# A change to a kernel

A Trainium2 kernel in raw Bass. Each change is traced through the code before it is run; then its result is given, and at the end why.

## The inputs

The reference program's inputs, by name, type and shape:

~~~text
L0_attn_x: float32 [4, 256, 256]
L0_attn_Wq: float32 [256, 256]
L0_attn_bq: float32 [256]
L0_attn_Wk: float32 [256, 256]
L0_attn_bk: float32 [256]
L0_attn_Wv: float32 [256, 256]
L0_attn_bv: float32 [256]
L0_attn_Wo: float32 [256, 256]
L0_attn_bo: float32 [256]
L0_ffn_router_weight: float32 [64, 256]
L0_ffn_gate_up_proj: float32 [64, 256, 192]
L0_ffn_down_proj: float32 [64, 96, 256]
L0_c: float32 [4, 256]
L0_wmod: float32 [256, 1536]
~~~

## The kernel

This version passes the check below. Parts that the changes do not touch are left out, as marked.

~~~python
import concourse.bass as bass
# ... lines 2 to 8 stand in the diff
    B, S, H = x.shape
    P = 128
    TPB = S // P
    HC = H // P
    NH = 16
    D = H // NH
    E, _, GU = gate_up.shape
    I = GU // 2
    K = 8
    CAP = 128
    TOK = B * S
    SLOTS = E * CAP
    ROW = H + 4
# ... lines 22 to 27 stand in the diff
    EARLY = 32
    GRP = 8
    SCALE = 1.0 / float(D) ** 0.5
    EPS = 1e-5
    FAR = -3.0e38
    BIGSLOT = 2 * SLOTS
    slot_rows = nc.dram_tensor("slot_rows", [SLOTS, ROW], FP32, kind="Internal").ap()
    sums = [nc.dram_tensor(f"sum{a}", [ACCROWS, H], FP32, kind="Internal").ap() for a in range(NACC)]
    mod_dram = nc.dram_tensor("mod_rows", [B, 2 * H], FP32, kind="Internal").ap()
    ctx = ExitStack()
    with ctx:
        def sb(name, shape, dt=FP32):
            return ctx.enter_context(nc.sbuf_tensor(name, shape, dt))
        def sem(name):
            return ctx.enter_context(nc.semaphore(name))
        arena = sb("arena", [P, E * EW])
        x_sb = sb("x_sb", [P, B * TPB, H])
        gbB = sb("gbB", [P, B, H])
        rows = sb("rows", [P, TPB, ROW])
        cst = sb("cst", [P, 4 * P + NH + E])
        ident = cst[:, 0:P]
        tok = sb("tok", [P, B * TPB + 1], I32)
        router_sb = sb("router_sb", [P, HC, E])
# ... lines 51 to 57 stand in the diff
                n = 1
                for d in shape:
                    n *= d
                w = n * (2 if dt in (BF16, FP16) else 4) // 4
                v = whole[0:parts, cur[0]:cur[0] + w]
                cur[0] += w
                assert cur[0] <= limit
                v = v if dt == FP32 else v.bitcast(dt)
# ... lines 66 to 69 left out
            return take
        ffn = region(stage, 0, stage.shape[1])
        xe = ffn([NXE, ROW])
        xeT = ffn([2, HC * CAP])
        tanhg = ffn([2, I])
        hid0 = ffn([2, I])
        hid = ffn([2, I])
        hidT = ffn([2, CAP], parts=I)
# ... lines 78 to 83 stand in the diff
        v_aug = scratch([TPB, NH, 32])
        qT = scratch([NH // 2, S], FP16)
        att_sb = scratch([2, 512])
        att_tok = scratch([TPB, H])
        attT = scratch([HC, S])
        rope2 = scratch([2 * H])
        wo_sb = scratch([HC, H])
        gaB = scratch([B, H])
# ... lines 92 to 104 left out
        before = region(arena, EARLY * EW, EARLY * EW + 2 * 4 * SC)
        wmod_sb = before([HC, 6 * H])
        at = EARLY * EW + 2 * 4 * SC + TPB * NH * 32
        before = region(arena, at, at + NH * S // 4)
        bias_p = before([3, P], BF16, parts=4 * H // P)
        at += NH * S // 4
        before = region(arena, at, at + 8 * H)
        bias_f = before([2, P], parts=4 * H // P)
# ... lines 113 to 120 stand in the diff
        rows2 = early([TPB, ROW])
        slot_idx2 = early([TPB, K], U32)
        ident16 = early([P], FP16)
        identb = early([P], BF16)
        maskb = early([P], BF16)
        maskTb = early([P], BF16)
        prefixb = early([P], BF16)
        onesb = sb("onesb", [P, P], BF16)[:, :]
# ... lines 129 to 131 left out
        condT = sb("condT", [P, 4, HC, B])
        modT = sb("modT", [P, 4, B])
        modT2 = sb("modT2", [P, 4, B])
        stats = sb("stats", [P, B * TPB, 6])
        mv1 = sb("mv1", [P, B * TPB, 2])
        neg_mean = sb("neg_mean", [P, B * TPB])
        dump = h2T
        rs1 = sb("rs1", [P, 4, B * TPB])
        mv2 = sb("mv2", [P, TPB, 2])
        rs2 = sb("rs2", [P, 4, TPB])
        rmax = sb("rmax", [P, TPB, NH])
# ... lines 143 to 145 left out
        rden = sb("rden", [P, TPB, NH])
        logit = early([TPB, E])
        logit_rep = early([TPB, E])
        top8 = sb("top8", [P, TPB, K])
        exp8 = sb("exp8", [P, TPB, K])
        sum8 = sb("sum8", [P, TPB])
        sel = early([TPB, E], BF16)
        seen = early([TPB + 1, E], BF16)
        code = early([2, TPB, E])
        code8 = sb("code8", [P, TPB, K])
        slot_idx = sb("slot_idx", [P, TPB, K], U32)
        bank = [ctx.enter_context(nc.psum_tensor(f"bank{i}", [P, 512], FP32)) for i in range(8)]
# ... lines 158 to 171 left out
        s_lw = [sem(f"late_experts_loaded{n}") for n in range(3)]
# ... lines 173 to 227 left out
        p_log = sem("logits_in_bank")
        v_top = sem("top8_ready")
        a_sum = sem("sum8_ready")
        v_sel = sem("picks_ready")
        p_cum = sem("ranks_in_bank")
        v_ones = sem("ones_ready")
        v_rank = sem("ranks_bank_free")
        v_slot = sem("slots_ready")
# ... lines 236 to 241 stand in the diff
        p_xeT = sem("xeT_in_bank")
        a_xeT = sem("xeT_ready")
        p_gu = sem("gate_up_in_bank")
        a_tg = sem("tanh_gate_ready")
        a_w = sem("gate_weight_ready")
        v_hid = sem("hidden_ready")
        p_hidT = sem("hiddenT_in_bank")
        a_hidT = sem("hiddenT_ready")
# ... lines 250 to 259 left out
        sum_ld = [[sem(f"sums_loaded{a}_{b}") for b in range(B)] for a in range(NACC)]
# ... lines 261 to 275 left out
        fold_order = sorted(range(NACC), key=lambda a: max(e for e in range(ADDED) if sum_of(e) == a))
        whole = fold_order[0]
# ... lines 278 to 285 left out
        def own_rows(b):
            return isinstance(b, int) and b == B - 2
        def rows_of(b):
            return rows2 if own_rows(b) else rows
        def slots_of(b):
            return slot_idx2 if own_rows(b) else slot_idx
        def wait_rows_free(eng, b):
            eng.wait_ge(g_free, (1, 2, 1, 3)[b] if isinstance(b, int) else b + 1)
        r2 = rope2.rearrange("p (t h) -> p t h", t=TPB)
        def rope_part(t, n):
            return (rope1[:, t, n * H:(n + 1) * H].rearrange("p (h o d) -> p h o d", h=NH, o=1)
                    .broadcast_to([P, NH, 2, D]))
# ... lines 298 to 300 left out
            def link(ins):
                n[0] += 1
                ins.then_inc(chain, 1)
                eng.wait_ge(chain, n[0])
# ... lines 305 to 309 left out
        def _(sp):
            wm = wmod.rearrange("(k p) n -> p k n", p=P)
            xr = x.rearrange("b (t p) h -> p (b t) h", p=P)
            sp.dma_start(x_sb[:, 0:TPB, :], xr[:, 0:TPB, :]).then_inc(s_x0, 16)
            sp.dma_start(condT[:, 0, :, :], cond).then_inc(s_ct, 16)
            sp.dma_start(wmod_sb[:, :, 0:2 * H], wm[:, :, 0:2 * H]).then_inc(s_m0, 16)
            sp.dma_start(bias_f[:, 0, :], bias).then_inc(s_bias, 16)
            sp.dma_start(cst[:, :], consts).then_inc(s_c, 16)
            sp.dma_start(wqkv_sb, wqkvT.rearrange("(k p) n -> p k n", p=P)).then_inc(s_w, 16)
            sp.dma_start(rope_sb[:, :, :, :], rope.rearrange("(t p) a d -> p t a d", p=P)).then_inc(s_rt, 16)
            sp.dma_start(tok[:, :], token_ids).then_inc(s_rt, 16)
            sp.dma_start(x_sb[:, TPB:, :], xr[:, TPB:, :]).then_inc(s_x, 16)
            sp.wait_ge(g_bias, 1)
            for third in range(3):
                sp.dma_start(bias3[third:third + 1, :].rearrange("c (k n) -> c k n", n=P),
                             bias_p[:, third, :]).then_inc(s_b3, 16)
            sp.dma_start(wmod_sb[:, :, 2 * H:], wm[:, :, 2 * H:]).then_inc(s_m, 16)
            sp.dma_start(wo_sb, woT.rearrange("(k p) n -> p k n", p=P)).then_inc(s_w2, 16)
            sp.dma_start(router_sb[:, :, :], routerT.rearrange("(k p) n -> p k n", p=P)).then_inc(s_w2, 16)
            def load_experts(e0, n, s):
                some = bass.ds(e0, n)
                for k in range(HC):
                    sp.dma_start(expert_w[:, some, k * (GU + 1):k * (GU + 1) + GU],
                                 gate_up[some, k * P:(k + 1) * P, :].rearrange("e p f -> p e f")).then_inc(s, 16)
                sp.dma_start(expert_w[0:I, some, HC * (GU + 1):EW],
                             down[some, :, :].rearrange("e i h -> i e h")).then_inc(s, 16)
            sp.wait_ge(s_zero, 1)
            def fill_slots(n):
                sp.dma_start(slot_rows[n * 1024:(n + 1) * 1024, :].rearrange("(e c) r -> c e r", c=CAP),
                             zero_row[:, None, :].broadcast_to([P, 8, ROW])).then_inc(s_fill, 16)
            for n in range(2):
                fill_slots(n)
            sp.wait_ge(a_mod, 1)
            sp.dma_start(mod_dram.rearrange("b (n p) -> (b n) p", p=P), mod_rows[:, :]).then_inc(s_md, 16)
            sp.wait_ge(s_md, 16)
            sp.dma_start(gaB, mod_dram[None, :, H:2 * H].broadcast_to([P, B, H])).then_inc(s_mb, 16)
            sp.dma_start(gbB[:, :, :], mod_dram[None, :, 0:H].broadcast_to([P, B, H])).then_inc(s_mb, 16)
            for n in range(2, 8):
                fill_slots(n)
            for a in range(NACC):
                sp.dma_start(sums[a].rearrange("(n p) h -> p n h", p=P),
                             zero_row[:, None, 0:H].broadcast_to([P, ACCROWS // P, H])).then_inc(s_fill, 16)
            for e0 in range(0, EARLY, GRP):
                load_experts(e0, GRP, s_ew)
            load_experts(EARLY + ANYTIME, E - EARLY - ANYTIME, s_ew)
# ... lines 355 to 364 stand in the diff
                    sp.wait_ge(v_meta, e - GRP + 1)
# ... lines 366 to 371 stand in the diff
                    load_slots(i, j, False)
            with sp.Fori(1, 6) as i:
                load_eight(i)
            sp.dma_start(token_sb, token_row.broadcast_to([P, TOK])).then_inc(s_tr, 16)
            with sp.Fori(6, E // GRP) as i:
                load_eight(i)
            for a in fold_order:
                sp.wait_ge(added[a], 16 * adds_before(ADDED, a))
                for b in range(B):
                    sp.dma_start(part[:, a, b, :, :],
                                 sums[a][b * S:(b + 1) * S, :].rearrange("(t p) h -> p t h", p=P)
                                 ).then_inc(sum_ld[a][b], 16)
            for b in range(B):
                sp.wait_ge(v_out, b + 1)
                sp.dma_start(out[b].rearrange("(t p) h -> p t h", p=P), x_sb[:, bass.ts(b, TPB), :]).then_inc(s_out, 16)
            sp.wait_ge(s_out, 16 * B)
        @block.gpsimd
        def _(pool):
# ... lines 390 to 399 left out
            nc.gpsimd.tensor_copy(zero_row[:, H + 2:H + 3].bitcast(I32), tok[:, B * TPB:B * TPB + 1]).then_inc(s_zero, 1)
            def fresh_rows(b):
                r = rows_of(b)
                nc.gpsimd.memset(r[:, :, H + 3:H + 4], 0.0)
                return nc.gpsimd.tensor_copy(r[:, :, H + 2:H + 3].bitcast(I32),
                                             tok[:, TPB * b:TPB * (b + 1)].rearrange("p (t o) -> p t o", o=1))
# ... lines 406 to 408 left out
            nc.gpsimd.memset(kz[:, :, :].bitcast(FP32), 0.0)
            pool.wait_ge(s_c, 16)
            nc.gpsimd.tensor_copy(ident16, ident)
# ... lines 412 to 414 left out
            nc.gpsimd.tensor_copy(identb, ident)
# ... lines 416 to 418 left out
            nc.gpsimd.tensor_copy(pickb[:, :, :], cst[:, 4 * P:4 * P + NH, None].broadcast_to([P, NH, P])).then_inc(g_csts, 1)
# ... lines 420 to 476 left out
            def scatter(b):
                src, idx = rows_of(b), slots_of(b)
                wait_rows_free(pool, b)
                pool.wait_ge(a_rows, b + 1)
                if b < B - 2:
                    pool.wait_ge(v_slot, TPB * (b + 1))
                    nc.gpsimd.tensor_copy(sent_idx[:, b, :, :], idx[:, :, :])
                    nc.gpsimd.tensor_copy(sent[:, b, :, :], src[:, :, :]).then_inc(g_sent, 1)
                    pool.wait_ge(g_sent, b + 1)
                    src, idx = sent[:, b, :, :], sent_idx[:, b, :, :]
                for t in range(TPB):
                    if b == B - 1:
                        pool.wait_ge(a_rows, B + t)
                    pool.wait_ge(v_slot, TPB * b + t + 1)
                    for k in range(K):
                        if b < B - 2:
                            beside(b, K * t + k)
                        elif b == B - 2:
# ... lines 495 to 506 stand in the diff
                pool.wait_ge(v_ye, e + 1)
                where = bass.IndirectOffsetOnAxis(ap=meta[:, 2, e:e + 1].bitcast(U32), axis=0)
                if adds_before(e, a):
                    pool.wait_ge(added[a], 16 * adds_before(e, a))
                    pool.indirect_dma_start(sums[a], where, ye_ring[e % RING], None, bounds_check=ACCROWS - 1,
                                            oob_is_err=True, compute_op=ALU.add).then_inc(added[a], 16)
                else:
                    pool.indirect_dma_start(sums[a], where, ye_ring[e % RING], None, bounds_check=ACCROWS - 1,
                                            oob_is_err=True).then_inc(added[a], 16)
# ... lines 516 to 518 left out
        def _(act):
# ... lines 520 to 538 left out
            def softmax(b, it):
                n = 0
                for g in range(4):
                    if g >= 2:
                        act.wait_ge(p_pv, 4 * b + g - 1)
                    for part in range(3):
                        act.wait_ge(p_s2, 12 * b + n + 1)
                        dst = probT[:, g % 2, part * 512:(part + 1) * 512]
                        nc.scalar.activation(dst, bank[4 + n % 3][:, :], ACT.Exp, scale=SCALE).then_inc(a_exp, 1)
# ... lines 548 to 558 left out
            def k_copy(it, t):
                act.wait_ge(p_qkT, 4 * it + 2 * t + 2)
                src = bank16[(0, 3)[t]].rearrange("p (g q) -> p g q", q=P)
                for half in range(2):
                    r = slice(64 * half, 64 * half + 64)
                    nc.scalar.activation(kz[r, half::2, t * P:(t + 1) * P], src[r, :, :], ACT.Copy).then_inc(a_kT, 1)
# ... lines 565 to 577 left out
            def h2_copy(b, ts, n, alt):
                act.wait_ge(p_h2T, n)
                q = slice(ts[0] * P, (ts[-1] + 1) * P)
                for k in range(HC):
                    src = back_bank("h2T", alt)[:, k * S:(k + 1) * S]
                    nc.scalar.activation(h2T[:, k, q], src[:, q], ACT.Identity, bias=modT2[:, k, bass.ds(b, 1)],
                                         scale=modT2[:, HC + k, bass.ds(b, 1)]).then_inc(a_h2T, 1)
            def rows_copy(b, ts, n, alt):
                act.wait_ge(p_rows, n)
                wait_rows_free(act, b)
                src = back_bank("h2T", alt)[:, :].rearrange("p (t h) -> p t h", t=TPB)
                nc.scalar.activation(rows_of(b)[:, tiles(ts), 0:H], src[:, tiles(ts), :], ACT.Copy).then_inc(a_rows, 1)
# ... lines 590 to 597 left out
            def statistics(n0, n1):
# ... lines 599 to 601 left out
                link(nc.scalar.activation(neg_mean[:, n0:n1], mv1[:, n0:n1, 0], ACT.Copy, scale=-1.0 / float(H) ** 0.5))
                for n in range(n0, n1):
                    last = nc.scalar.activation(dump[:, n % TPB, :], x_sb[:, n, :], ACT.Square, scale=1.0 / float(H) ** 0.5,
# ... lines 605 to 659 left out
            def expert_steps(i, j, first, last):
                s = GRP * i + j
                if not last:
                    act.wait_ge(p_xeT, s + 1)
                    if not (first and j < 2):
                        act.wait_ge(p_gu, s - 1)
                    nc.scalar.activation(xeT[:, j % 2, :], bank[j % 2][:, 0:HC * CAP], ACT.Copy).then_inc(a_xeT, 1)
                if not (first and j < 1) and not (last and j > 0):
                    q = (j - 1) % GRP
                    act.wait_ge(p_gu, s)
                    act.wait_ge(v_meta, s)
                    if not (first and j < 3):
                        act.wait_ge(v_hid, s - 2)
                    nc.scalar.activation(tanhg[:, q % 2, :], bank[2 + q % 2][:, 0:I], ACT.Tanh, scale=0.5).then_inc(a_tg, 1)
                    if not first:
                        act.wait_ge(v_ye, s - GRP + (j == 0))
                    nc.scalar.activation(gatew[:, q:q + 1], bank[2 + q % 2][:, GU:GU + 1], ACT.Exp,
                                         bias=meta[:, 0, bass.ds(s - 1, 1)]).then_inc(a_w, 1)
                if not (first and j < 2) and not (last and j > 1):
                    q = (j - 2) % GRP
                    act.wait_ge(p_hidT, s - 1)
                    if not (first and j < 4):
                        act.wait_ge(p_ye, s - 3)
                    nc.scalar.activation(hidT[:, q % 2, :], bank[4 + q % 2][0:I, 0:CAP], ACT.Copy).then_inc(a_hidT, 1)
# ... lines 684 to 706 left out
        def _(pe):
            mm = nc.tensor.matmul
            def keep_warm(n, idle=bank[0]):
                for _ in range(n):
                    mm(idle[:, :], onesb, onesb[:, None, :].broadcast_to([P, 4, P]), start=True, stop=True)
            pe.wait_ge(v_ones, 1)
            keep_warm(10)
            pe.wait_ge(v_silu, 1)
            pe.wait_ge(s_m0, 16)
            for n in range(4):
                for k in range(HC):
                    last = mm(bank[4][:, n * B:(n + 1) * B], wmod_sb[:, k, n * P:(n + 1) * P], condT[:, 3, k, :],
# ... lines 719 to 721 left out
            def mod_columns(n0, n1):
                pe.wait_ge(s_m, 16)
                for n in range(n0, n1):
                    c = (n - 4 + HC) % (4 * HC)
                    for k in range(HC):
                        last = mm(bank[7][:, c * B:(c + 1) * B], wmod_sb[:, k, n * P:(n + 1) * P], condT[:, 3, k, :],
                                  start=k == 0, stop=k == HC - 1)
                last.then_inc(p_mod, 1)
            def mod_transpose():
                pe.wait_ge(v_mod, 1)
                nc.tensor.transpose(bank[7][0:B * 2 * HC, P:2 * P], gates.rearrange("p b n -> p (b n)"),
                                    ident).then_inc(p_modR, 1)
            def front(it):
                if not isinstance(it, int) or it > 0:
                    pe.wait_ge(a_kT, 2 * TPB * it)
                pe.wait_ge(v_xn, it + 1)
                for t in range(TPB):
                    for k in range(HC):
                        last = nc.tensor.transpose(bank[3][:, k * S + t * P:k * S + (t + 1) * P],
                                                   xn[:, t, k * P:(k + 1) * P], ident)
                last.then_inc(p_xnT, 1)
            def qkv(it, t, what=(0, 1)):
                pe.wait_ge(a_h1T, HC * (it + 1))
                for n in what:
                    dst, c0, c1 = ((bank[1 + t][:, :], 0, 2 * H), (bank[3][:, t * H:(t + 1) * H], 2 * H, 3 * H))[n]
                    for k in range(HC):
                        mm(dst, h1T[:, k, t * P:(t + 1) * P], wqkv_sb[:, k, c0:c1], start=k == 0, stop=False)
                    if isinstance(it, int) and it == 0 and t == 0:
                        pe.wait_ge(s_b3, 48)
                    mm(dst, ones3, bias3[:, c0:c1], start=False, stop=True).then_inc((p_qkv, p_v)[n], 1)
            def split_transposes(it, t):
# ... lines 753 to 755 left out
                for src, bk in ((q_split, (1, 2)[t]), (k_split, (0, 3)[t])):
                    flat = src[:, t, :, :, :].rearrange("p h a c -> p (h a c)")
# ... lines 758 to 760 left out
            def scores_for_max(it, n0, n1, b):
                for n in range(n0, n1):
# ... lines 763 to 772 left out
                    mm(view[:, :, w - P:w], identb, maskb[:, None, :].broadcast_to([P, len(heads), P]),
                       start=True, stop=False, skip_group_check=True)
                    for i, h in enumerate(heads):
                        last = mm(view[:, i, :], qT[:, h // 2, qt * P:(qt + 1) * P], kz[:, h, 0:w],
                                  start=False, stop=i == len(heads) - 1, skip_group_check=True)
                    last.then_inc(p_s1, 1)
            def neg_transposes(it):
                pe.wait_ge(v_neg, it + 1)
                if not isinstance(it, int) or it > 0:
# ... lines 782 to 786 left out
            def attend(b):
                pe.wait_ge(a_negT, b + 1)
                n = 0
                def pv(g):
# ... lines 791 to 795 left out
                    for kt in range(TPB):
                        for i, h in enumerate(groups[g]):
                            c = (g % 2) * S
                            src = (probT[:, g % 2, i * S:(i + 1) * S] if kt == 0 else
                                   probT[:, g % 2, 4 * S + i * P:4 * S + (i + 1) * P])
                            last = mm(bank[7][32 * i:32 * i + 32, c + kt * P:c + S], v_aug[:, kt, h, :], src,
                                      start=kt == 0, stop=kt == TPB - 1, skip_group_check=True)
                    last.then_inc(p_pv, 1)
                for g in range(4):
                    for heads, kt in ((groups[g][0:2], 0), (groups[g][2:4], 0), (groups[g], 1)):
# ... lines 806 to 810 left out
                        mm(view[:, :, 0:P], identb, maskTb[:, None, :].broadcast_to([P, len(heads), P]),
                           start=True, stop=False, skip_group_check=True)
                        for i, h in enumerate(heads):
                            mm(view[:, i, :], kz[:, h, kt * P:(kt + 1) * P], qT[:, h // 2, kt * P:S],
                               start=False, stop=False, skip_group_check=True)
                            last = mm(view[:, i, :], pickb[:, h, :], negT[:, kt * P:S],
# ... lines 817 to 822 left out
            def att_transposes(b):
                pe.wait_ge(a_att, 2 * b + 2)
                for t in range(TPB):
                    for g in range(4):
                        last = nc.tensor.transpose(bank[4 + t][:, g * P:(g + 1) * P],
                                                   att_sb[:, g // 2, (g % 2) * S + t * P:(g % 2) * S + (t + 1) * P], ident)
                    last.then_inc(p_attq, 1)
            def out_transposes(b, ts, alt):
                for t in ts:
                    pe.wait_ge(v_att, TPB * b + t + 1)
                    for k in range(HC):
                        last = nc.tensor.transpose(back_bank("attT", alt)[:, k * S + t * P:k * S + (t + 1) * P],
                                                   att_tok[:, t, k * P:(k + 1) * P], ident)
                last.then_inc(p_attT, 1)
            def o_proj(ts, n, alt):
                pe.wait_ge(a_attT, n)
                for t in ts:
                    dst = back_bank("o", alt)[:, t * H:(t + 1) * H]
                    for k in range(HC):
                        mm(dst, attT[:, k, t * P:(t + 1) * P], wo_sb[:, k, :], start=k == 0, stop=False)
                    last = mm(dst, ones3, bias3[:, 3 * H:4 * H], start=False, stop=True)
                last.then_inc(p_o, 1)
            def h2_transposes(b, ts, n, alt):
                for t in ts:
                    pe.wait_ge(a_xn2, TPB * b + t + 1)
                    for k in range(HC):
                        last = nc.tensor.transpose(back_bank("h2T", alt)[:, k * S + t * P:k * S + (t + 1) * P],
                                                   r2[:, t, k * P:(k + 1) * P], ident)
                last.then_inc(p_h2T, 1)
            def rows_transposes(ts, alt):
                for t in ts:
                    for k in range(HC):
                        last = nc.tensor.transpose(back_bank("h2T", alt)[:, t * H + k * P:t * H + (k + 1) * P],
                                                   h2T[:, k, t * P:(t + 1) * P], ident)
                last.then_inc(p_rows, 1)
            def router(ts, n, alt):
                pe.wait_ge(a_h2T, HC * n)
                for t in ts:
                    for k in range(HC):
                        last = mm(back_bank("router", alt)[:, t * E:(t + 1) * E], h2T[:, k, t * P:(t + 1) * P],
                                  router_sb[:, k, :], start=k == 0, stop=k == HC - 1)
                last.then_inc(p_log, 1)
            def ranks(ts, n, alt):
                pe.wait_ge(v_sel, n)
                for t in ts:
                    dst = back_bank("router", alt)[:, 256 + t * E:256 + (t + 1) * E]
                    mm(dst, prefixb, sel[:, t, :], start=True, stop=False)
                    last = mm(dst, onesb, seen[:, t, :], start=False, stop=True)
                last.then_inc(p_cum, 1)
            def one_round(it, more):
# ... lines 873 to 884 left out
                else:
                    keep_warm(6)
# ... lines 887 to 897 left out
                else:
                    keep_warm(4, bank[3])
# ... lines 900 to 903 left out
                else:
                    keep_warm(6, bank[3])
                neg_transposes(it)
            front(0)
            keep_warm(2)
# ... lines 909 to 940 left out
            keep_warm(4, bank[4])
            h2_transposes(B - 1, (0,), B, 0)
            router((0,), B, 0)
            rows_transposes((0,), 0)
            keep_warm(2, bank[3])
            h2_transposes(B - 1, (1,), B + 1, 1)
            ranks((0,), B, 0)
            router((1,), B + 1, 1)
# ... lines 949 to 957 stand in the diff
                s = GRP * i + j
                if not last_:
# ... lines 960 to 967 stand in the diff
                    pe.wait_ge(a_xeT, s)
                    if not (first and j < 3):
                        pe.wait_ge(v_hid, s - 2)
                        pe.wait_ge(a_w, s - 2)
                    for k in range(HC):
                        last = mm(bank[2 + q % 2][:, 0:GU + 1], xeT[:, q % 2, k * CAP:(k + 1) * CAP],
                                  expert_w[:, s - 1, k * (GU + 1):(k + 1) * (GU + 1)], start=k == 0, stop=k == HC - 1)
                    last.then_inc(p_gu, 1)
                if not (first and j < 2) and not (last_ and j > 1):
                    q = (j - 2) % GRP
                    pe.wait_ge(v_hid, s - 1)
                    if not (first and j < 4):
                        pe.wait_ge(a_hidT, s - 3)
                    nc.tensor.transpose(bank[4 + q % 2][0:I, 0:CAP], hid[:, q % 2, :], ident).then_inc(p_hidT, 1)
                if not (first and j < 3):
                    q = (j - 3) % GRP
                    pe.wait_ge(a_hidT, s - 2)
                    if not (first and j < 5):
                        pe.wait_ge(v_ye, s - 4)
                    mm(bank[6 + q % 2][:, 0:H], hidT[:, q % 2, :], expert_w[0:I, s - 3, HC * (GU + 1):EW],
# ... lines 988 to 994 left out
            for n in range(3):
                pe.wait_ge(s_lw[n], 16 * 3)
# ... lines 997 to 1002 left out
            pe.wait_ge(a_xeT, E)
            pe.wait_ge(v_hid, E)
            for b in range(B):
                for t in range(TPB):
                    dst = bank[b][:, t * H:(t + 1) * H]
                    of = b * S + t * P
                    for n in range(NPICK):
                        if (b, t) == (0, 0):
                            pe.wait_ge(v_low, n + 1)
                        for y in (own_high, own_mid, own_low):
                            last = mm(dst, picked[:, n, of:of + P], y[:, n, :], start=n == 0 and y is own_high,
# ... lines 1014 to 1016 left out
        def _(dve):
# ... lines 1018 to 1021 left out
            link(V.scalar_tensor_tensor(condT[:, 2, :, :], condT[:, 1, :, :], 1.0, condT[:, 0, :, :], ALU.add, ALU.mult))
            V.tensor_scalar(condT[:, 3, :, :], condT[:, 2, :, :], 0.5, None, ALU.mult).then_inc(v_silu, 1)
            def statistics(n0, n1):
# ... lines 1025 to 1028 left out
                V.tensor_scalar(rs1[:, 0, n0:n1], mv1[:, n0:n1, 1], EPS, None, ALU.add).then_inc(v_var1, 1)
            def refine(rs):
                link(V.scalar_tensor_tensor(rs[:, 1, :], rs[:, 2, :], -0.5, rs[:, 2, :], ALU.mult, ALU.mult))
                link(V.tensor_tensor(rs[:, 1, :], rs[:, 1, :], rs[:, 0, :], ALU.mult))
                link(V.scalar_tensor_tensor(rs[:, 3, :], rs[:, 1, :], 1.5, rs[:, 2, :], ALU.add, ALU.mult))
# ... lines 1034 to 1037 left out
            def modulation_front():
# ... lines 1039 to 1041 left out
                V.tensor_scalar(modT[:, 2:4, :], modv[:, 2:4, :], 1.0, None, ALU.add).then_inc(v_modT, 1)
            def modulation_columns():
# ... lines 1044 to 1046 left out
                link(V.tensor_scalar(modT2[:, HC:2 * HC, :], cols[:, 3 * HC:4 * HC, :], 1.0, None, ALU.add))
                g = gates
                link(V.tensor_copy(g, bank[7][:, 0:B * 2 * HC].rearrange("p (n b) -> p b n", b=B)))
                link(V.tensor_scalar(mod_t[:, 0, :, :], g, 0.0, 2.0, ALU.is_ge, ALU.mult))
                link(V.tensor_scalar(mod_t[:, 0, :, :], mod_t[:, 0, :, :], 1.0, None, ALU.subtract))
                link(V.scalar_tensor_tensor(mod_t[:, 1, :, :], g, -1.0, g, ALU.mult, ALU.max))
                V.scalar_tensor_tensor(g, mod_t[:, 1, :, :], 0.25, mod_t[:, 0, :, :], ALU.max,
                                       ALU.mult).then_inc(v_mod, 1)
            def normalise(it):
                for t in range(TPB):
                    n = TPB * it + t
                    ins = V.tensor_scalar(xn[:, t, :], x_sb[:, n, :], mv1[:, n, 0:1], rs1[:, 3, bass.ts(n, 1)],
                                          ALU.subtract, ALU.mult)
# ... lines 1060 to 1063 left out
            def rope_tile(it, t):
# ... lines 1065 to 1069 left out
                cos = rope_sb[:, t, 0, None, :].broadcast_to([P, heads, D])
                sin = rope_sb[:, t, 1, :].rearrange("p (i two) -> p i two", two=2)
                link(V.tensor_tensor(rope1[:, t, :].rearrange("p (m d) -> p m d", d=D),
                                     qk.rearrange("p (m d) -> p m d", d=D), cos, ALU.mult))
                for o in range(2):
                    link(V.tensor_tensor(r2[:, :, :, o], pairs[:, :, :, 1 - o],
                                         sin[:, None, :, o].broadcast_to([P, heads, D // 2]), ALU.mult))
                V.tensor_tensor(rope1[:, t, :], rope1[:, t, :], rope2, ALU.add).then_inc(v_rope, 1)
# ... lines 1078 to 1083 left out
            def q_copy(it, t):
                dve.wait_ge(p_qkT, 4 * it + 2 * t + 1)
                src = bank16[(1, 2)[t]].rearrange("p (g q) -> p g q", q=P)
                V.tensor_copy(qT[:, :, t * P:(t + 1) * P], src).then_inc(v_qT, 1)
            def maxima(it, n0, n1):
                for n in range(n0, n1):
# ... lines 1090 to 1093 left out
                    src = bank[4 + n % 3][:, 0:nh * w].rearrange("p (h k) -> p h k", k=w)
                    h0 = par + 8 * half + 2 * i0
                    V.tensor_reduce(rmax[:, qt, h0:h0 + 2 * nh - 1:2], src, AX.X, ALU.max).then_inc(v_max, 1)
            def split_maxima(it):
                dve.wait_ge(v_max, 12 * (it + 1))
                link(V.tensor_scalar(negr[:, :, :], rmax[:, :, :], -1.0, None, ALU.mult))
                link(V.tensor_copy(neg2[:, :, 0, :], negr[:, :, :]))
                V.tensor_tensor(neg2[:, :, 1, :], negr[:, :, :], neg2[:, :, 0, :], ALU.subtract).then_inc(v_neg, 1)
            def attention_out(b):
                for t in range(TPB):
                    dve.wait_ge(p_attq, TPB * b + t + 1)
                    src = bank[4 + t][:, :].rearrange("p (m c) -> p m c", c=32)
                    link(V.reciprocal(rden[:, t, :], src[:, :, D]))
                    dst = att_tok[:, t, :].rearrange("p (m par d) -> p par m d", par=2, d=D)
                    V.tensor_tensor(dst, src[:, :, 0:D].rearrange("p (par m) d -> p par m d", par=2),
                                    rden[:, t, :].rearrange("p (par m o) -> p par m o", par=2, o=1).broadcast_to([P, 2, NH // 2, D]),
                                    ALU.mult).then_inc(v_att, 1)
            def residual(b, ts, n, alt):
# ... lines 1112 to 1115 left out
                link(V.tensor_tensor(r2[:, for_all, :], back_bank("o", alt)[:, :].rearrange("p (t h) -> p t h", t=TPB)[:, for_all, :],
                                     mrow(b, ts), ALU.mult))
                link(V.tensor_tensor(xb, xb, r2[:, for_all, :], ALU.add))
# ... lines 1119 to 1122 left out
                V.tensor_scalar(rs2[:, 0, for_all], mv2[:, for_all, 1], EPS, None, ALU.add).then_inc(v_x2, 1)
            def finish_rstd(ts, n):
# ... lines 1125 to 1127 left out
                V.scalar_tensor_tensor(rs2[:, 1, a], mv2[:, a, 0], -1.0, rs2[:, 3, a], ALU.mult, ALU.mult).then_inc(v_nm, 1)
            def picks(b, ts, n, alt):
# ... lines 1130 to 1133 left out
                if not isinstance(n, int):
# ... lines 1135 to 1141 left out
                if len(ts) == TPB:
                    link(last)
                    last = V.tensor_tensor(seen[:, 1, :], seen[:, 0, :], sel[:, 0, :], ALU.add)
                last.then_inc(v_sel, 1)
                V.tensor_scalar(rows_of(b)[:, a, H:H + 1], top8[:, a, 0:1], -1.0, None, ALU.mult).then_inc(v_top, 1)
                dve.wait_ge(v_sel, n)
                if ts == (0,):
                    link(V.tensor_tensor(seen[:, 1, :], seen[:, 0, :], sel[:, 0, :], ALU.add))
                base = cst[:, None, 4 * P + NH:4 * P + NH + E].broadcast_to([P, len(ts), E])
                link(V.tensor_tensor(code[:, 1, a, :], sel[:, a, :], base, ALU.mult))
            def slots(b, ts, n, alt):
                a = tiles(ts)
                dve.wait_ge(a_sum, TPB * b + ts[-1] + 1)
                link(V.reciprocal(rows_of(b)[:, a, H + 1], sum8[:, a]))
                dve.wait_ge(p_cum, n)
                rank = back_bank("router", alt)[:, 256:256 + TPB * E].rearrange("p (t e) -> p t e", t=TPB)[:, a, :]
                link(V.scalar_tensor_tensor(code[:, 0, a, :], rank, -1.0, code[:, 1, a, :], ALU.mult, ALU.add))
                V.scalar_tensor_tensor(code[:, 0, a, :], rank, float(CAP), code[:, 0, a, :], ALU.is_le, ALU.mult).then_inc(v_rank, 1)
                dve.wait_ge(v_rank, n + 1)
                if len(ts) == TPB:
                    link(V.tensor_tensor(seen[:, 0, :], seen[:, TPB - 1, :], sel[:, TPB - 1, :], ALU.add))
# ... lines 1163 to 1168 stand in the diff
            chain_count = [0]
            plain_link, plain_clear = link, clear
            def link(ins):
                chain_count[0] += 1
                plain_link(ins)
            def clear():
                chain_count[0] = 0
                plain_clear()
            def mrow(b, ts):
                return gaB[:, bass.ts(b, 1), :].broadcast_to([P, len(ts), H])
# ... lines 1179 to 1199 left out
            V.tensor_scalar(rs1[:, 0, 2 * TPB:], mv1[:, 2 * TPB:, 1], EPS, None, ALU.add).then_inc(v_var1, 1)
# ... lines 1201 to 1234 left out
            one_round(B - 1, False)
            clear()
            attention_out(B - 1)
            residual(B - 1, (0,), B, 0)
            finish_rstd((0,), B)
            residual(B - 1, (1,), B + 1, 1)
            finish_rstd((1,), B + 1)
            picks(B - 1, (0,), B, 0)
# ... lines 1243 to 1255 stand in the diff
                    dve.wait_ge(a_w, s)
                    if not (first and j < 3):
                        dve.wait_ge(p_hidT, s - 2)
                    link(V.scalar_tensor_tensor(hid0[:, q % 2, :], tanhg[:, q % 2, :], 1.0, gu[:, 0:I], ALU.add, ALU.mult))
                    V.scalar_tensor_tensor(hid[:, q % 2, :], hid0[:, q % 2, :], 0.5, gu[:, I:GU],
                                           ALU.mult, ALU.mult).then_inc(v_hid, 1)
                if not (first and j < 3) and not own:
                    q = (j - 3) % GRP
# ... lines 1264 to 1268 left out
                    V.tensor_scalar(ye_ring[(s - 3) % RING], bank[6 + q % 2][:, 0:H], gatew[:, q:q + 1],
                                    meta[:, 1, s - 3:s - 2],
                                    ALU.mult, ALU.mult).then_inc(v_ye, 1)
            def pick_tokens(e):
# ... lines 1273 to 1276 left out
                link(V.tensor_copy(token_f[:, n:n + 1], xe[:, j, H + 2:H + 3].bitcast(I32)))
                V.tensor_scalar(picked[:, n, :], token_sb, token_f[:, n:n + 1], None, ALU.is_equal).then_inc(v_pick, 1)
            def gate_of_own(e):
                n, q = e - ADDED, e % GRP
                dve.wait_ge(a_w, e + 1)
                V.tensor_tensor(own_gate[:, n:n + 1], gatew[:, q:q + 1], meta[:, 1, e:e + 1], ALU.mult).then_inc(v_gate, 1)
            def rest_of_high(e):
                n, q = e - ADDED, e % GRP
                dve.wait_ge(a_high, n + 1)
                V.scalar_tensor_tensor(own_ye[:, n, :], bank[6 + q % 2][:, 0:H], own_gate[:, n:n + 1], own_high[:, n, :],
                                       ALU.mult, ALU.subtract).then_inc(v_ye, 1)
# ... lines 1288 to 1291 left out
            def add_sum(b, a):
                dve.wait_ge(sum_ld[a][b], 16)
                return V.tensor_tensor(part[:, whole, b, :, :], part[:, whole, b, :, :], part[:, a, b, :, :], ALU.add)
            def add_late(b):
                dve.wait_ge(p_late, b + 1)
                return V.tensor_tensor(part[:, whole, b, :, :], part[:, whole, b, :, :],
                                       bank[b][:, :].rearrange("p (t h) -> p t h", t=TPB), ALU.add)
            def gated(b):
                s0 = part[:, whole, b, :, :]
                ts = slice(TPB * b, TPB * b + TPB)
                link(V.tensor_tensor(s0, s0, gbB[:, b:b + 1, :].broadcast_to([P, TPB, H]), ALU.mult))
                return V.tensor_tensor(x_sb[:, ts, :], x_sb[:, ts, :], s0, ALU.add)
            for s in range(E + 4):
                if s < E and s % RING == 0:
                    clear()
                if s < E + 3:
                    expert_steps(s)
                if ADDED <= s - 1 < E:
                    gate_of_own(s - 1)
                if ADDED <= s - 3 < E:
                    rest_of_high(s - 3)
                if ADDED <= s - 4 < E:
# ... lines 1314 to 1327 stand in the diff
    import concourse.bacc as bacc
    from concourse.bass_utils import run_bass_kernel_spmd
    a = {n.removeprefix("L0_"): np.asarray(v) for n, v in inputs.items()}
    f32 = np.float32
    B, S, H = a["attn_x"].shape
    D, P, E, CAP = 16, 128, a["ffn_router_weight"].shape[0], 128
    half = D // 2
    inv = (1.0 / np.float32(10000.0) ** (np.arange(half, dtype=f32) / f32(half))).astype(f32)
    ang = np.arange(S, dtype=f32)[:, None] * inv[None, :]
    cos = np.repeat(np.cos(ang), 2, axis=-1)
    sin = np.repeat(np.sin(ang), 2, axis=-1)
    sin[:, 0::2] *= -1
    rope = np.stack([cos, sin], 1).astype(f32)
    r = np.arange(P)
    consts = np.concatenate([
        np.eye(P),
        np.where(r[None, :] <= r[:, None], 0.0, -1e30),
        np.where(r[None, :] >= r[:, None], 0.0, -1e30),
        r[:, None] <= r[None, :],
        (r[:, None] % 16 == np.arange(16)[None, :]) & (r[:, None] < 32),
        np.broadcast_to(2 * E * CAP + 1 - CAP * np.arange(E), (P, E)),
    ], 1).astype(f32)
    token_ids = (r[:, None] + P * np.arange(B * S // P + 1)[None, :]).astype(np.int32)
    arrays = {
        "x": a["attn_x"],
        "wqkvT": np.ascontiguousarray(np.concatenate([a["attn_Wq"], a["attn_Wk"], a["attn_Wv"]], 0).T),
        "bias": np.concatenate([a["attn_bq"], a["attn_bk"], a["attn_bv"], a["attn_bo"]]).reshape(-1, P),
        "woT": np.ascontiguousarray(a["attn_Wo"].T),
        "routerT": np.ascontiguousarray(a["ffn_router_weight"].T),
        "gate_up": a["ffn_gate_up_proj"],
        "down": a["ffn_down_proj"],
        "cond": np.ascontiguousarray(a["c"].T.reshape(H // P, P, B).transpose(1, 0, 2)),
        "wmod": a["wmod"],
        "rope": rope,
# ... lines 1362 to 1367 stand in the diff
            for n, v in arrays.items()]
    args.append(nc.dram_tensor("out_y", (B, S, H), mybir.dt.float32, kind="ExternalOutput").ap())
    adaln_moe_program(nc, *args)
    got = run_bass_kernel_spmd(nc, [{f"in_{n}": v for n, v in arrays.items()}], core_ids=[0])
    return got.results[0]["out_y"]
~~~

## The check

Each version is built for the chip and then run in the instruction-level simulator with its race detector on. The run must end, and the outputs must be finite and agree with the reference within bounds. A version can fail by a data race, a semaphore race, a deadlock, NaN or inf, wrong values, a read of memory that it has not written, or a refusal by the build. The simulator fills memory that was never written with NaN and refuses most reads of bytes that still belong to an earlier tile.

## Change 1, to the kernel above

~~~diff
--- before.py
+++ after.py
@@ -2,7 +2,7 @@
 from concourse import mybir
 from contextlib import ExitStack
 def adaln_moe_program(nc, x, wqkvT, bias, woT, routerT, gate_up, down, cond, wmod,
-                      rope, consts, token_ids, token_row, out):
+                      rope, consts, token_ids, token_row, code_row, out):
     FP32, BF16, FP16 = mybir.dt.float32, mybir.dt.bfloat16, mybir.dt.float16
     I32, U32 = mybir.dt.int32, mybir.dt.uint32
     ACT, ALU, AX = mybir.ActivationFunctionType, mybir.AluOpType, mybir.AxisListType
@@ -22,6 +22,7 @@
     NACC = 3
     RING = 16
     NPICK = 9
+    FIRST = 5
     ADDED = E - NPICK
     ACCROWS = TOK + CAP
     EW = HC * (GU + 1) + H
@@ -51,7 +52,7 @@
         zero_row = sb("zero_row", [P, ROW])
         expert_w = arena[:, :].rearrange("p (e w) -> p e w", w=EW)
         NXE = 8
-        stage = sb("stage", [P, NXE * (ROW + 5) + 2 * HC * CAP + 6 * I + 2 * CAP + 224 + 5 * H])
+        stage = sb("stage", [P, NXE * (ROW + 5) + 2 * HC * CAP + 6 * I + 2 * CAP + 224 + 5 * H + 10])
         def region(whole, at, limit):
             cur = [at]
             def take(shape, dt=FP32, parts=P):
@@ -78,6 +79,7 @@
         gatew = ffn([NXE])
         meta = ffn([4, E])
         ye_more = ffn([5, H])
+        first_token = ffn([2, FIRST])
         SC = TPB * S - P
         scratch = region(arena, EARLY * EW, E * EW)
         probT = scratch([2, 4 * SC])
@@ -113,8 +115,13 @@
         early = region(stage, 0, stage.shape[1])
         rope_sb = sb("rope_sb", [P, TPB, 2, D])
         kz = sb("kz", [P, NH, S], FP16)
-        ye_ring = [kz[:, 2 * n:2 * n + 2, :].bitcast(FP32).rearrange("p a d -> p (a d)") for n in range(8)]
-        ye_ring += [ye_more[:, n, :] for n in range(5)]
+        kz_part = [kz[:, 2 * n:2 * n + 2, :].bitcast(FP32).rearrange("p a d -> p (a d)") for n in range(8)]
+        ye_ring = [ye_more[:, n, :] for n in range(5)] + kz_part[4:8] + kz_part[0:4]
+        ones_at = kz[:, 0:8, :].bitcast(FP32).rearrange("p a d -> p (a d)")
+        own_slots = ones_at[:, 0:FIRST * CAP].rearrange("p (e c) -> p e c", c=CAP)
+        own_meta = ones_at[:, FIRST * CAP:FIRST * CAP + 3]
+        code_table = (kz[:, 8:16, :].bitcast(FP32).rearrange("p a d -> p (a d)")[:, 0:FIRST * CAP]
+                      .rearrange("p (e c) -> p e c", c=CAP))
         ye_ring += [rows[:, t, 0:H] for t in range(TPB)] + [zero_row[:, 0:H]]
         sent = early([2, TPB, ROW])
         sent_idx = early([2, TPB, K], U32)
@@ -236,6 +243,9 @@
         g_sent = sem("rows_moved")
         g_free = sem("rows_free")
         g_scat = sem("rows_scattered")
+        g_last = sem("last_rows_scattered")
+        s_cr = sem("code_row_loaded")
+        v_own = sem("own_slots_ready")
         g_rcol = sem("router_columns")
         xe_ld = [sem(f"slot_rows_loaded{j}") for j in range(NXE)]
         v_meta = sem("meta_copied")
@@ -355,10 +365,11 @@
             sp.wait_ge(p_qkT, 4 * B)
             load_experts(EARLY + AFTER_QK, ANYTIME - AFTER_QK, s_lw[0])
             sp.wait_ge(p_pv, 4 * B)
+            sp.dma_start(code_table, code_row.rearrange("o (e c) -> o e c", c=CAP).broadcast_to([P, FIRST, CAP])).then_inc(s_cr, 16)
             load_experts(EARLY, AFTER_PV, s_lw[1])
             sp.wait_ge(v_slot, B * TPB)
             load_experts(EARLY + AFTER_PV, AFTER_QK - AFTER_PV, s_lw[2])
-            sp.wait_ge(g_scat, 16 * K * B * TPB)
+            sp.wait_ge(g_scat, 16 * K * (B * TPB - 1))
             def load_slots(i, j, first):
                 e = GRP * i + j
                 if not first:
@@ -366,6 +377,8 @@
                     sp.wait_ge(p_xeT, e - GRP + 1)
                 sp.dma_start(xe[:, j, :], slot_rows.rearrange("(e c) r -> c e r", c=CAP)[:, e, :]).then_inc(xe_ld[j], 16)
             for j in range(GRP):
+                if j == FIRST:
+                    sp.wait_ge(g_last, 16 * K)
                 load_slots(0, j, True)
             def load_eight(i):
                 for j in range(GRP):
@@ -495,12 +508,14 @@
                             beside_last_attention(K * t + k)
                         pool.indirect_dma_start(
                             slot_rows, bass.IndirectOffsetOnAxis(ap=idx[:, t, k:k + 1], axis=0),
-                            src[:, t, :], None, bounds_check=SLOTS - 1, oob_is_err=False).then_inc(g_scat, 16)
+                            src[:, t, :], None, bounds_check=SLOTS - 1,
+                            oob_is_err=False).then_inc(g_last if (b, t) == (B - 1, TPB - 1) else g_scat, 16)
                         if b < B - 2 and (t, k) == (0, 0):
                             fresh_rows((1, B - 1)[b]).then_inc(g_free, 1)
             for b in range(B):
                 scatter(b)
-            pool.wait_ge(g_scat, 16 * K * B * TPB)
+            for n in range(3):
+                pool.wait_ge(s_lw[n], 16 * 3)
             router_columns(EARLY, E)
             def add_expert(e):
                 a = sum_of(e)
@@ -949,9 +964,10 @@
             rows_transposes((1,), 1)
             ranks((1,), B + 1, 1)
             pe.wait_ge(v_slot, TPB * B)
-            keep_warm(60, bank[4])
-            pe.wait_ge(g_scat, 16 * K * B * TPB)
+            keep_warm(30, bank[4])
+            pe.wait_ge(g_scat, 16 * K * (B * TPB - 1))
             keep_warm(3, bank[4])
+            pe.wait_ge(v_own, 1)
             pe.wait_ge(g_rcol, HC)
             pe.wait_ge(s_ew, 16 * 3 * (EARLY // GRP + 1))
             def expert_steps(i, j, first, last_):
@@ -960,8 +976,17 @@
                     pe.wait_ge(xe_ld[j], 16 * i + 16)
                     if not (first and j < 2):
                         pe.wait_ge(a_xeT, s - 1)
+                    if first and 2 <= j < FIRST + 2:
+                        pe.wait_ge(v_meta, s - 1)
                     for k in range(HC):
-                        last = nc.tensor.transpose(bank[j % 2][:, k * CAP:(k + 1) * CAP], xe[:, j, k * P:(k + 1) * P], ident)
+                        dst = bank[j % 2][:, k * CAP:(k + 1) * CAP]
+                        if first and j < FIRST:
+                            mm(dst, xe[:, j, k * P:(k + 1) * P], ident, start=True, stop=False)
+                            mm(dst, rows[:, TPB - 1, k * P:(k + 1) * P], own_slots[:, j, :], start=False, stop=True)
+                        else:
+                            last = nc.tensor.transpose(dst, xe[:, j, k * P:(k + 1) * P], ident)
+                    if first and j < FIRST:
+                        last = mm(bank[j % 2][:, HC * CAP:HC * CAP + 3], own_slots[:, j, :], own_meta, start=True, stop=True)
                     last.then_inc(p_xeT, 1)
                 if not (first and j < 1) and not (last_ and j > 0):
                     q = (j - 1) % GRP
@@ -1163,6 +1188,9 @@
                 for t in ts:
                     link(V.max(code8[:, t, :], code[:, 0, t, :]))
                 for t in ts:
+                    if isinstance(b, int) and (b, t) == (B - 1, TPB - 1):
+                        link(V.scalar_tensor_tensor(code8[:, t, :], code8[:, t, :], float(2 * SLOTS - FIRST * CAP), code8[:, t, :],
+                                                    ALU.is_le, ALU.mult))
                     V.tensor_scalar(slots_of(b)[:, t, :], code8[:, t, :], -1.0, float(BIGSLOT), ALU.mult, ALU.add).then_inc(v_slot, 1)
             def n_chain():
                 return chain_count[0]
@@ -1243,13 +1271,28 @@
             slots(B - 1, (0,), B, 0)
             picks(B - 1, (1,), B + 1, 1)
             slots(B - 1, (1,), B + 1, 1)
+            dve.wait_ge(s_cr, 16)
+            t = TPB - 1
+            V.tensor_tensor(own_slots, code_table, code[:, 0, t, 0:FIRST, None].broadcast_to([P, FIRST, CAP]), ALU.is_equal)
+            V.tensor_copy(own_meta[:, 0:2], rows[:, t, H:H + 2])
+            V.tensor_scalar(own_meta[:, 2:3], tok[:, B * TPB - 1:B * TPB], 1.0, None, ALU.add).then_inc(v_own, 1)
             def expert_steps(s):
                 j, first, last_ = s % GRP, s < GRP, s >= E
                 own = s - 3 >= ADDED
                 if not last_:
                     dve.wait_ge(xe_ld[j], 16 * (s // GRP) + 16)
-                    V.tensor_copy(meta[:, 0:3, s:s + 1],
-                                  xe[:, j, H:H + 3].rearrange("p (c o) -> p c o", o=1)).then_inc(v_meta, 1)
+                    if s < FIRST:
+                        dve.wait_ge(a_xeT, s + 1)
+                        got = bank[j % 2][:, HC * CAP:HC * CAP + 3]
+                        was, now = first_token[:, 0, s:s + 1], first_token[:, 1, s:s + 1]
+                        V.tensor_tensor(meta[:, 0:2, s], xe[:, j, H:H + 2], got[:, 0:2], ALU.add)
+                        link(V.tensor_scalar(was, xe[:, j, H + 2:H + 3].bitcast(I32), 1.0, None, ALU.add))
+                        link(V.scalar_tensor_tensor(now, got[:, 2:3], 0.0, was, ALU.is_equal, ALU.mult))
+                        link(V.tensor_tensor(now, now, got[:, 2:3], ALU.add))
+                        V.tensor_scalar(meta[:, 2, s:s + 1].bitcast(I32), now, -1.0, None, ALU.add).then_inc(v_meta, 1)
+                    else:
+                        V.tensor_copy(meta[:, 0:3, s:s + 1],
+                                      xe[:, j, H:H + 3].rearrange("p (c o) -> p c o", o=1)).then_inc(v_meta, 1)
                 if not (first and j < 1) and not (last_ and j > 0):
                     q = (j - 1) % GRP
                     gu = bank[2 + q % 2]
@@ -1314,14 +1357,17 @@
                     rest_of_mid(s - 4)
                 if ADDED <= s + 5 < E:
                     pick_tokens(s + 5)
+            for b in range(B):
+                dve.wait_ge(sum_ld[whole][b], 16)
+                if b < 2:
+                    link(add_late(b))
             for a in fold_order[1:-1]:
                 for b in range(B):
-                    if a == fold_order[1]:
-                        dve.wait_ge(sum_ld[whole][b], 16)
                     link(add_sum(b, a))
             for b in range(B):
                 link(add_sum(b, fold_order[-1]))
-                link(add_late(b))
+                if b >= 2:
+                    link(add_late(b))
                 gated(b).then_inc(v_out, 1)
 def kernel(**inputs):
     import numpy as np
@@ -1362,6 +1408,7 @@
         "consts": consts,
         "token_ids": token_ids,
         "token_row": np.arange(B * S).astype(np.float16)[None, :],
+        "code_row": (2 * E * CAP - np.arange(5 * CAP)).astype(f32)[None, :],
     }
     nc = bacc.Bacc("TRN2", target_bir_lowering=False, num_devices=1)
     args = [nc.dram_tensor(f"in_{n}", v.shape, mybir.dt.from_np(v.dtype), kind="ExternalInput").ap()
~~~

### Trace

1. Hunks in order.
- Signature and constants: new input `code_row`; `FIRST = 5`.
- `stage` grows by 10 words; `first_token = ffn([2, FIRST])`.
- `ye_ring` is permuted; `own_slots`, `own_meta` and `code_table` alias `kz`.
- New semaphores `g_last`, `s_cr`, `v_own`.
- SP: loads `code_table`, waits for 7 of 8 tiles on `g_scat`, and waits `g_last` before slot load j=5.
- Pool: the last tile's scatters count on `g_last`; `router_columns(EARLY, E)` now follows `s_lw` waits.
- PE: shorter warm-up, `v_own` wait, matmul pairs for experts 0 to 4, and a 3-column matmul into banks 0/1.
- DVE: masks the last tile's `code8`, builds `own_slots`/`own_meta`, adds a meta path for s<5, reorders the final sums.
- Host: `code_row` added.

2. Space. With H=256, HC=2, K=8, the `stage` formula covers `xe` 8·260, `xeT` 2·HC·CAP, three 2I buffers, `hidT` 2·CAP, `gatew`+`meta` as 8·5+224=264 (8+4·64, taking E=64), and `ye_more` 5H. The added 10 equals 2·5. The region assert therefore holds; SBUF grows by 40 bytes per partition.

3. `kz` views. `kz` is [P,16,256] FP16, so `kz[:, 0:8]` is 1024 fp32 words. `own_slots` takes 640 and `own_meta` 3. `code_table` takes 640 of the other half. Could attention still be reading `kz`? SP issues the load after `sp.wait_ge(p_pv, 4 * B)`, and PE scores precede the last `pv` in a queue whose matmuls complete in order. DVE then takes `dve.wait_ge(s_cr, 16)` before writing `own_slots`. Closed.

4. Ring. Slots are 5 `ye_more` + 4 + 4 `kz` + 2 `rows` + 1 `zero_row` = 16. Expert 5 first overwrites `code_table`, whose only reader is an earlier DVE instruction. Expert 9 first overwrites the `own_slots` half; PE last reads that at expert 4, and DVE has waited on much later PE counts by then. Slot 14 is `rows[:, 1]`, read by the `g_last` scatters; SP waits `g_last` before loading `xe[5]`, and DVE waits `xe_ld[5]` at s=5, well before expert 14.

5. Arithmetic. A selected code is 2·SLOTS+1−128e−rank, with rank starting at 1, so it is 2·SLOTS−slot. `code_table` is 2·SLOTS−(128e+c), the same number, exact in fp32. The mask keeps `code8 <= 2*SLOTS - 640`, that is slot ≥ 640; others become 0, slot 2·SLOTS, dropped by `bounds_check=SLOTS - 1, oob_is_err=False`. `own_slots` uses the unmasked `code`. Unselected codes are ≤0 and match nothing. Each token of tile 7 therefore reaches experts 0 to 4 by one-hot and the rest by scatter.

6. Token ids. `tok[:, 7]` + 1 goes through the one-hot. Where `got[:, 2]` is 0, `now` is the row's own id + 1; otherwise it is the late token + 1. Subtracting 1 into the I32 view restores the id. The slot in DRAM holds the zero row there, so the sums with `xe` add the right row, provided `zero_row` is zero in columns 0 to H+1; its memset is left out.

7. DRAM race on `slot_rows`? SP reads experts 0 to 4 while `g_last` scatters may be running. `g_scat` reaches 16·8·7=896 only when all seven other tiles have landed. The masked indices never address rows below 640, so no byte is shared. Might a detector charge the whole tensor to each scatter? The passing loop already issues scatters to `slot_rows` whose printed lines have no wait on one another; whole-tensor accounting would object to those as well. This is an inference, since helper lines are left out.

8. `stage` reuse. `xe[0:5]` covers words 0 to 1299. By the printed order `sent`, `sent_idx` and `rows2` begin there, all used by scatters counted in `g_scat`. `code` lies past word 2080, so the late read of it by `own_slots` is not under `xe`. `xeT` or a later FFN buffer may cover it, but PE's first expert waits `v_own`, and ACT writes `xeT` only after `p_xeT`.

9. Is `rows[:, 1, 0:H]` ready for PE? ACT writes it in `rows_copy`, and the reduced `g_scat` count only implies `a_rows` ≥ 4. However, DVE's `slots` for the last tile waits `a_sum`, which ACT raises after that copy; PE waits `v_slot, TPB * B` and `v_own, 1`. The `a_sum` increments are left out. ACT's read of the back bank is ordered by the same `a_sum` and `v_slot` path.

10. `router_columns` after `s_lw`. It writes columns in the late arena. The three loads wait for `p_qkT`, `p_pv` and `v_slot` 8 and overwrite the same scratch, so their completion implies scratch readers have finished. Nothing SP waits for there depends on later Pool work, so no cycle.

11. PSUM banks 0/1. The third matmul's `start=True` clears the bank's bits, as the Trainium skill's PSUM page says, but both k groups have finished and data stay. DVE reads `got` after `a_xeT` s+1, hence after ACT's copy of that bank. PE returns to the bank at j after `v_meta` ≥ j−1 and `a_xeT`: j=2 needs 1, j=6 needs 5. No overlap.

12. Deadlock by hand. s=0: PE p_xeT=1, ACT a_xeT=1, DVE v_meta=1. s=1: ACT copies, then needs p_gu 1 and v_meta 1, both available; DVE waits a_xeT 2, then a_w 1. s=2: PE needs v_meta 1; s=3 needs 2; s=4 needs 3. Each comes from an earlier DVE step, and DVE's new wait at s asks for only the copy ACT makes at the start of its step s. s=5 needs `g_last`, from Pool scatters issued before Pool's expert work. It progresses.

13. DVE chains. `was`, `now` and the masked `code8` are each linked before being read. The unlinked `meta[:, 0:2]`, `own_slots` and `own_meta` writes precede the incrementing instruction on a strict FIFO engine. Each takes at most one PSUM tensor input and starts at partition 0.

14. Final sums. `sum_ld[whole][b]` is awaited for all b before use; `add_late` 0 and 1 wait `p_late` 1 and 2, which PE reaches without DVE's tail. Each addition into `part[:, whole, b]` is linked, every late sum added once.

15. Weighing: no certain fault found. The riskiest new accesses are SP's read of experts 0 to 4 during the `g_last` scatters, closed by the `ALU.is_le` mask, and PE's read of `rows[:, TPB - 1]`, closed by `pe.wait_ge(v_slot, TPB * B)` behind DVE's `a_sum` wait. The forecast is a pass, with a data race as the remaining doubt.

Verdict before the run: it passes the check (chance of passing: 79 in 100).

### Result

The version passed the check. It also gave the right result on a Trainium2 chip.

## Why change 1 passed

A near version failed with a data race:

~~~text
PsumBankConflict: PSUM bank conflict (core 0): Activation READ(bank0) and the earlier DVE READ(bank0) both use PSUM bank 0, partitions 0-31, and nothing orders them: the earlier instruction is DVE instruction #301 and engine Activation is only synchronized with DVE instructions through #300.
Prior Instruction I-4326 : DVE TensorTensor wait:S[xeT_in_bank]>=1 out=[dt.float32@stage_set+3432:[[4978, 128], [64, 2]]] in=[dt.float32@stage_set+256:[[4978, 128], [1, 2]], dt.float32@bank0_set+256:[[512, 128], [1, 2]]] op=AluOpType.add 
[cut]
~~~

From that version to this one:

~~~diff
--- before.py
+++ after.py
@@ -1283,5 +1283,5 @@
                     dve.wait_ge(xe_ld[j], 16 * (s // GRP) + 16)
                     if s < FIRST:
-                        dve.wait_ge(p_xeT, s + 1)
+                        dve.wait_ge(a_xeT, s + 1)
                         got = bank[j % 2][:, HC * CAP:HC * CAP + 3]
                         was, now = first_token[:, 0, s:s + 1], first_token[:, 1, s:s + 1]
~~~

The weak place is PSUM banks 0 and 1 during the first five experts. One bank now holds the transposed rows in columns 0 to 255, which ACT copies to `xeT`, and the three columns from `HC * CAP` = 256, which DVE reads as `got`. PE's single `p_xeT` increment makes both ready at once. `dve.wait_ge(a_xeT, s + 1)` holds DVE until ACT's copy has finished. In the other direction `pe.wait_ge(v_meta, s - 1)` stops PE from refilling the bank before DVE is done, and ACT's next copy of that bank waits for that refill.

The near version waited on `p_xeT` instead. The message names the DVE `TensorTensor` with `wait:S[xeT_in_bank]>=1` that reads `bank0_set+256`: this is the `meta[:, 0:2, s]` add at s=0. The Activation read is cut off; it is likely the copy to `xeT`. Their columns are disjoint and both only read.

The rule is in the message and in the Trainium skill's PSUM page alike: two engines on one bank and quadrant must be ordered, reads against reads included. The near version was not run on a chip as far as is shown; by that page it could collide there.

The trace in hindsight. The forecast was right. Step 11 decided it: "DVE reads `got` after `a_xeT` s+1, hence after ACT's copy of that bank" is the very order that the near version lacked, and its counts hold (j=2 needs `v_meta` 1, j=6 needs 5). Step 15 ranked other accesses as riskier. 

Step 6 rested on an unseen memset, step 7 on an inference about how the detector treats DRAM, step 9 on unseen `a_sum` increments, and step 13 on queue order for unlinked DVE writes. The result leaves no fault in the simulator at steps 7 and 9; the chip run gave the right result, which does not prove each order there.

To carry over. When a change lets a second engine read spare columns of a PSUM bank that another engine already reads, check that one read waits for the other's completion, not merely for the matmul that filled the bank, and that the refill waits for both.
